# A change to a kernel

A Trainium2 kernel in raw Bass. Each change is traced through the code before it is run; then its result is given, and at the end why.

## The inputs

The reference program's inputs, by name, type and shape:

~~~text
x: float32 [16, 128, 256]
ctx_2048: float32 [16, 128, 256]
g_xattn: float32 [1]
g_ffn: float32 [1]
L0_xattn_gamma: float32 []
L0_ffn_gate_w: float32 [256, 768]
L0_ffn_up_w: float32 [256, 768]
L0_ffn_down_w: float32 [768, 256]
L0_ffn_gate_scale: float32 [768]
L0_ffn_up_scale: float32 [768]
L0_ffn_down_scale: float32 [256]
~~~

## The kernel

This version passes the check below. Parts that the changes do not touch are left out, as marked.

~~~python
import concourse.bass as bass
from concourse import mybir
from contextlib import ExitStack
NB = 16
D = 128
L = 256
NH = 8
DH = D // NH
# ... lines 9 to 17 stand in the diff
SLOTW = 32
I = 768
IT = I // P
HT = L // P
CH = 4
NCH = NB // CH
TOK = CH * P
EPS = 1e-5
E4M3_MIN_EXP = 2.0 ** -6
E4M3_MAGIC = 1.5 * 2.0 ** 20
def build(nc, x, ctx, g_xattn, g_ffn, gamma, gate_w, up_w, down_w, gate_scale, up_scale, down_scale, out):
    f32, f32r, bf16, f16, u32 = (mybir.dt.float32, mybir.dt.float32r, mybir.dt.bfloat16,
# ... lines 30 to 34 left out
    with es:
        def sb(name, shape, dt=f32):
            return es.enter_context(nc.sbuf_tensor(name, shape, dt))
        def sem(name):
# ... lines 39 to 68 stand in the diff
        rstd = sb("rstd", [P, NB])
        mhalf = sb("mhalf", [P, NB])
        gates = sb("gates", [P, 3])
        tanhs = sb("tanhs", [P, 2])
        c_att = sb("c_att", [P, 1])
        gs = sb("gs", [P, IT])
        us = sb("us", [P, IT])
        gs_half = sb("gs_half", [P, IT])
# ... lines 77 to 88 stand in the diff
        yo = sb("yo", [P, 2, L])
        o_sb = sb("o_sb", [P, 2, L])
# ... lines 91 to 97 stand in the diff
        w_in = sem("w_in")
        consts = sem("consts")
        ones_set = sem("ones_set")
        veps_ok = sem("veps_ok")
        rstd_ok = sem("rstd_ok")
# ... lines 103 to 112 stand in the diff
        max_ok = sem("max_ok")
        mt_ok = sem("mt_ok")
# ... lines 115 to 117 left out
        exp_ok = sem("exp_ok")
        vt_ok = sem("vt_ok")
# ... lines 120 to 131 stand in the diff
        pool_o = sem("pool_order")
        taken = sems("taken", 2)
        w_exp_ok = sem("w_exp_ok")
        w_ok = sem("w_ok")
# ... lines 136 to 147 left out
        o_ok = sem("o_ok")
        out_ok = sems("out_ok", 2)
# ... lines 150 to 153 left out
        block = es.enter_context(nc.Block())
        def has(i, k, off):
# ... lines 156 to 161 stand in the diff
            return i + (k + off) // RING, (k + off) % RING
        def steps(eng, step):
            for k in range(RING):
                step(0, k)
            with eng.Fori(1, NB // RING - 1) as i:
                for k in range(RING):
# ... lines 168 to 203 stand in the diff
                for part in range(MAXROWS):
# ... lines 205 to 238 stand in the diff
                    load_maxima(i, k, 1, 0)
# ... lines 240 to 292 stand in the diff
        def _(pool):
            n_pool = [0]
            def link(ins):
                n_pool[0] += 1
                ins.then_inc(pool_o, 1)
                pool.wait_ge(pool_o, n_pool[0])
            link(nc.gpsimd.memset(ident[:], 0.0))
            nc.gpsimd.affine_select(out=ident[:], in_=ident[:], compare_op=ALU.not_equal, fill=1.0, base=0,
# ... lines 301 to 363 stand in the diff
                                        mhalf[:, 0:CH], ALU.pow).then_inc(r2_ok, 1)
            def chunk(c, last):
                for it in range(IT):
                    n = IT * c + it
                    pool.wait_ge(fh_ok, n + 1)
                    nc.gpsimd.tensor_tensor(f_lo[:, it, :], fu[:, it % 2, :], f_hi[:, it, :].bitcast(f32),
                                            ALU.subtract).then_inc(fl_ok, 1)
# ... lines 371 to 381 stand in the diff
                r, s = rs(i, k, off)
                b = RING * r + s
                act.wait_ge(vt_ok, b + 1)
                act.wait_ge(ones_set, 1)
                if has(i, k, off - 2):
                    act.wait_ge(pv_ok, b - 1)
                src = ps[:, PS_M, 0:LT * P].rearrange("p (t h d) -> p t h d", t=LT, h=NH)
                nc.scalar.copy(v_t[:, s % 2, :, :, 1:1 + DH], src).then_inc(vt_sb, 1)
            v_out(0, 0, 0)
            def step(i, k):
                b = RING * i + k
                for p in range(4):
                    if has(i, k, 0):
                        act.wait_ge(st_ok, 4 * b + p + 1)
                        if p == 0 and has(i, k, -2):
                            act.wait_ge(pv_ok, b - 1)
                        bank = PS_ST + 2 * (p % 2)
                        nc.scalar.activation(p_t[:, k % 2, 2 * p:2 * p + 2, :], ps[:, bank:bank + 2, :], ACT.Exp,
                                             scale=DH ** -0.5).then_inc(exp_ok, 1)
                    if p == 1 and has(i, k, -1):
                        r, s = rs(i, k, -1)
# ... lines 403 to 410 stand in the diff
            steps(act, step)
            def chunk_high(c):
                act.wait_ge(t_ok, c + 1)
                nc.scalar.copy(x_t[:, 0], ps[:, PS_T:PS_T + HT, :]).then_inc(hi_ok, 1)
            chunk_high(0)
            def chunk(c, last):
                for it in range(IT):
                    n = IT * c + it
                    act.wait_ge(gu_ok, n + 1)
                    if it >= 2:
                        act.wait_ge(fu_ok, n - 1)
                    nc.scalar.activation(th[:, it % 2, :], ps[:, PS_GU + 2 * (it % 2), :], ACT.Tanh,
                                         scale=gs_half[:, it:it + 1]).then_inc(th_ok, 1)
                    act.wait_ge(fu_ok, n + 1)
                    nc.scalar.copy(f_hi[:, it, :], fu[:, it % 2, :]).then_inc(fh_ok, 1)
                if not last:
                    chunk_high(c + 1)
            act.wait_ge(coef_ok, 1)
            with act.Fori(0, NCH - 1) as c:
                chunk(c, False)
            chunk(NCH - 1, True)
        @block.vector
        def _(v):
            n_dve = [0]
            def link(ins):
# ... lines 436 to 482 stand in the diff
                    v.wait_ge(mt_ok, before)
                nc.vector.tensor_reduce(neg_max[:, quad, LT * h:LT * (h + 1)],
                                        ps[:, PS_S + h % 2, :].rearrange("p (t l) -> p t l", t=LT),
                                        axis=AX.X, op=ALU.max, negate=True).then_inc(max_ok, 1)
            def split_max(i, k, off, quad):
# ... lines 488 to 493 left out
                src = ps[0:QUAD * LT, PS_M, 0:P]
                nc.vector.tensor_copy(max_t[:, quad, 0, :], src).then_inc(mt_hi, 1)
                v.wait_ge(mt_hi, 2 * b + quad + 1)
                nc.vector.tensor_tensor(max_t[:, quad, 1, :], src, max_t[:, quad, 0, :],
                                        ALU.subtract).then_inc(mt_split, 1)
# ... lines 499 to 502 left out
            for idx in range(8, 12):
                reduce_max(idx, 1, idx % 4, 0)
                if idx == 9:
# ... lines 506 to 543 stand in the diff
                    v.wait_ge(n2_stats, CH * c + q + 1)
                    apart(v, 1)
                    nc.vector.bn_aggr(mv[:, q, :], stats[:, q, :]).then_inc(n2_aggr, 1)
                v.wait_ge(n2_aggr, CH * c + CH)
                nc.vector.tensor_scalar(veps[:, bass.ds(CH * c, CH)], mv[:, 0:CH, 1], EPS, None,
                                        ALU.add).then_inc(v2_ok, CH)
            def norm_apply(c):
# ... lines 551 to 553 left out
                for q in range(CH):
                    t = CH * c + q
                    nc.vector.tensor_scalar(xn2[:, q, :], x_sb[:, bass.ds(t, 1), :].rearrange("p a l -> p (a l)"),
                                            mv[:, q, 0:1], rstd[:, bass.ds(t, 1)],
                                            ALU.subtract, ALU.mult).then_inc(n2_ok, 1)
            def chunk_low(c):
                v.wait_ge(hi_ok, c + 1)
# ... lines 561 to 578 stand in the diff
                    nc.vector.scalar_tensor_tensor(ga[:, it % 2, :], th[:, it % 2, :], 1.0,
                                                   ps[:, PS_GU + 2 * (it % 2), :], ALU.add, ALU.mult).then_inc(ga_ok, 1)
                    v.wait_ge(ga_ok, n + 1)
                    if it >= 2 or not isinstance(c, int) or c > 0:
                        v.wait_ge(fl_ok, n - 1)
# ... lines 584 to 589 stand in the diff
                        norm_apply(c + 1)
                if not last:
                    chunk_low(c + 1)
                for q in range(CH):
                    t = CH * c + q
                    n = q % 2
                    v.wait_ge(y_ok, t + 1)
                    nc.vector.tensor_tensor(yo[:, n, :], ps[:, PS_Y + n, 0:L], ds_row[:], ALU.mult).then_inc(yo_ok, 1)
                    v.wait_ge(yo_ok, t + 1)
                    if q >= 2 or not isinstance(c, int) or c > 0:
                        v.wait_ge(out_ok[n], 16 * (2 * c + q // 2))
# ... lines 601 to 607 stand in the diff
        @block.tensor
        def _(pe):
            def scores(idx, r, s, h):
                if not isinstance(idx, int) or idx >= 2:
                    pe.wait_ge(max_ok, idx - 1)
                for t in range(LT):
                    last = nc.tensor.matmul(ps[:, PS_S + h % 2, L * t:L * (t + 1)],
                                            q_st[0:KS, s, h, P * t:P * (t + 1)], k_st[0:KS, s, h, :],
                                            start=True, stop=True)
                last.then_inc(s_ok, 1)
# ... lines 618 to 642 left out
            def transpose_ctx(i, k, off):
# ... lines 644 to 648 left out
                for t in range(LT):
                    last = nc.tensor.transpose(ps[:, PS_M, P * t:P * (t + 1)], ctx_t[:, s, P * t:P * (t + 1)], ident[:])
                last.then_inc(vt_ok, 1)
            def weighted(i, k, off, quad):
# ... lines 653 to 659 left out
                for t in range(LT):
                    for j in range(QUAD):
                        h = QUAD * quad + j
                        last = nc.tensor.matmul(ps[32 * j:32 * (j + 1), PS_U, L * quad:L * (quad + 1)],
                                                v_t[:, s % 2, t, h, :], p_t[:, s % 2, h, L * t:L * (t + 1)],
                                                start=(t == 0), stop=(t == LT - 1))
                if quad == 1:
# ... lines 667 to 678 stand in the diff
                    transpose_max(0, 0, 0, 1)
            pe.wait_ge(ones_set, 1)
            def step(i, k):
                b = RING * i + k
                for p in range(4):
                    if has(i, k, 0):
                        scores_t(i, k, p)
                    off = 1 if p < 2 else 2
# ... lines 687 to 693 stand in the diff
                    if p == 0 and has(i, k, 1):
                        transpose_max(i, k, 1, 0)
                    if p == 0 and has(i, k, -1):
                        weighted(i, k, -1, 1)
                    if p == 1 and has(i, k, 1):
                        transpose_ctx(i, k, 1)
                    if p == 2 and has(i, k, 1):
                        transpose_max(i, k, 1, 1)
                    if p == 2 and has(i, k, 0):
                        weighted(i, k, 0, 0)
            steps(pe, step)
            def transposes(c):
                pe.wait_ge(n2_ok, CH * (c + 1))
                for q in range(CH):
                    for ht in range(HT):
                        last = nc.tensor.transpose(ps[:, PS_T + ht, P * q:P * (q + 1)],
# ... lines 710 to 738 left out
            def chunk(c, last):
                gate_up(c)
                if not last:
                    transposes(c + 1)
                down(c)
# ... lines 744 to 767 left out
~~~

## The check

Each version is built for the chip and then run in the instruction-level simulator with its race detector on. The run must end, and the outputs must be finite and agree with the reference within bounds. A version can fail by a data race, a semaphore race, a deadlock, NaN or inf, wrong values, a read of memory that it has not written, or a refusal by the build. The simulator fills memory that was never written with NaN and refuses most reads of bytes that still belong to an earlier tile.

## Change 1, to the kernel above

~~~diff
--- before.py
+++ after.py
@@ -9,9 +9,13 @@
 P = 128
 LT = L // P
 NPART = 3
-Q_PART = [0, 0, 0, 1, 1, 2]
-K_PART = [0, 1, 2, 0, 1, 0]
-KS = DH * len(Q_PART)
+GB = P // DH
+NG = NB // GB
+HH = NH // 2
+NPROD = 6
+Q_RUNS = [(0, 3, 0, 0), (3, 2, 1, 0), (5, 1, 2, 0)]
+K_RUNS = [(0, 3, 0, 1), (3, 2, 0, 1), (5, 1, 0, 1)]
+KS = DH * NPROD
 MAXROWS = 2
 RING = 4
 QUAD = 4
@@ -39,30 +43,28 @@
             return es.enter_context(nc.semaphore(name))
         def sems(name, n=RING):
             return [sem(f"{name}{j}") for j in range(n)]
-        q_scr = nc.dram_tensor("q_scr", (NB, NPART, DH, NH, L), bf16, kind="Internal").ap()
-        k_scr = nc.dram_tensor("k_scr", (NB, NPART, DH, NH, L), bf16, kind="Internal").ap()
-        s_scr = nc.dram_tensor("s_scr", (NB, NH, L), f32, kind="Internal").ap()
-        r_scr = nc.dram_tensor("r_scr", (NB, NH, L), f32, kind="Internal").ap()
+        stacks = nc.dram_tensor("stacks", (NB, DH, NPROD, 2, NH, L), bf16, kind="Internal").ap()
+        u_scr = nc.dram_tensor("u_scr", (NB, QUAD, P // QUAD, 2, L), f32, kind="Internal").ap()
+        r_scr = nc.dram_tensor("r_scr", (NB, 2, QUAD, L), f32, kind="Internal").ap()
         ident = sb("ident", [P, P])
-        x_sb = sb("x_sb", [P, NB, L])
+        x_sb = sb("x_sb", [P, NG * NH, L])
+        c_sb = sb("c_sb", [P, NG * NH, L])
+        xn = sb("xn", [P, NH, L])
+        rest = sb("rest", [P, HH, L])
+        q_parts = sb("q_parts", [P, NPART, NH, L], bf16)
+        k_parts = sb("k_parts", [P, NPART, NH, L], bf16)
         ctx_t = sb("ctx_t", [P, RING, L])
-        xn = sb("xn", [P, 2, L])
-        rest = sb("rest", [P, L])
-        rest_v = sb("rest_v", [P, L])
-        q_parts = sb("q_parts", [P, 2, NPART, L], bf16)
-        k_parts = sb("k_parts", [P, 2, NPART, L], bf16)
-        q_st = sb("q_st", [P, RING, NH, L], bf16)
-        k_st = sb("k_st", [P, RING, NH, L], bf16)
+        st = sb("st", [P, RING, 2, NH, L], bf16)
+        q_st, k_st = st[:, :, 0], st[:, :, 1]
         neg_max = sb("neg_max", [P, 2, QUAD * LT])
         max_t = sb("max_t", [QUAD * LT, 2, MAXROWS, P], bf16)
         p_t = sb("p_t", [P, 2, NH, LT * L])
+        rest_v = p_t[:, 1, 0:2, :].rearrange("p a l -> p (a l)").rearrange("p (h l) -> p h l", h=HH)
         v_t = sb("v_t", [P, 2, LT, NH, SLOTW])
         u_sb = sb("u_sb", [P, 2, 2, L])
-        s_sp = sb("s_sp", [P, RING, NH * L // P])
-        r_sp = sb("r_sp", [P, RING, NH * L // P])
-        u_n = sb("u_n", [P, RING, L])
-        r_n = sb("r_n", [P, RING, L])
-        a_n = sb("a_n", [P, 2, L])
+        s_sp = sb("s_sp", [P, GB * NH * L // P])
+        r_sp = sb("r_sp", [P, GB * NH * L // P])
+        u_n, r_n = c_sb[:, 0:NH, :], c_sb[:, NH:2 * NH, :]
         stats = sb("stats", [P, NB, 6])
         mv = sb("mv", [P, NB, 2])
         veps = sb("veps", [P, NB])
@@ -77,12 +79,13 @@
         gus = sb("gus", [P, IT])
         ds_row = sb("ds_row", [P, L])
         w_raw = [sb("wg_raw", [P, HT, I]), sb("wu_raw", [P, HT, I]), sb("wd_raw", [P, IT, L])]
-        w_exp = [sb(f"w_exp{m}", [P, HT * I]) for m in range(2)]
+        w_exp = k_parts[:].rearrange("p c h l -> p (c h l)")[:, 0:2 * HT * I].bitcast(f32)
         wg = sb("wg", [P, HT, I], f16)
         wu = sb("wu", [P, HT, I], f16)
         wd = sb("wd", [P, IT, L], f32r)
-        xn2 = sb("xn2", [P, CH, L])
-        x_t = sb("x_t", [P, 2, HT, TOK], f16)
+        xn2 = xn[:, 0:CH, :]
+        x_t = q_parts[:].rearrange("p c h l -> p (c h l)")[:, 0:2 * HT * TOK].bitcast(f16).rearrange(
+            "p (a t n) -> p a t n", a=2, t=HT)
         th, ga, fu = (p_t[:, 0, 2 * m:2 * m + 2, :] for m in range(3))
         f_hi = sb("f_hi", [P, IT, TOK], f32r)
         f_lo = sb("f_lo", [P, IT, TOK], f32r)
@@ -91,7 +94,8 @@
         ps = es.enter_context(nc.psum_tensor("ps", [P, 8, 512], f32))
         PS_S, PS_ST, PS_U, PS_M = 0, 2, 6, 7
         PS_GU, PS_T, PS_Y = 0, 4, 6
-        x_in = sems("x_in", 5)
+        x_in = sems("x_in", 2 * NG)
+        c_in = sems("c_in", 2 * NG)
         ctx_in = sems("ctx_in")
         gates_in = sem("gates_in")
         scales_in = sem("scales_in")
@@ -103,10 +107,13 @@
         tanh_ok = sem("tanh_ok")
         coef_ok = sem("coef_ok")
         xn_ok = sem("xn_ok")
-        q_split = sem("q_split")
-        k_split = sem("k_split")
-        pre_split = sem("pre_split")
-        scr_out = sems("scr_out")
+        q_split0 = sem("q_split0")
+        q_split1 = sem("q_split1")
+        k_hi = sem("k_hi")
+        k_rest = sem("k_rest")
+        k_split0 = sem("k_split0")
+        k_split1 = sem("k_split1")
+        scr_out = sems("scr_out", 2 * NG)
         st_in = sems("st_in")
         mx_in = [sems(f"mx_in{q}_") for q in range(2)]
         s_ok = sem("s_ok")
@@ -120,12 +127,12 @@
         vt_sb = sem("vt_sb")
         pv_ok = sem("pv_ok")
         u_ok = sem("u_ok")
-        u_in = sems("u_in")
-        sum_out = sems("sum_out")
-        sum_in = sems("sum_in")
+        u_out = sems("u_out")
+        u_in = sems("u_in", NG)
+        sum_in = sems("sum_in", NG)
         rec_ok = sem("rec_ok")
-        rec_out = sems("rec_out")
-        rec_in = sems("rec_in")
+        rec_out = sems("rec_out", NG)
+        rec_in = sems("rec_in", NG)
         att_ok = sem("att_ok")
         x1_ok = sem("x1_ok")
         dve = sem("dve_order")
@@ -156,6 +163,8 @@
             return not isinstance(i, int) or 0 <= RING * i + k + off < NB
         def apart(eng, which):
             eng.sem_inc(taken[which], 1)
+        def first(i):
+            return isinstance(i, int) and i == 0
         def final(i):
             return isinstance(i, int) and i == NB // RING - 1
         def rs(i, k, off):
@@ -168,36 +177,31 @@
                     step(i, k)
             for k in range(RING):
                 step(NB // RING - 1, k)
-            for k in range(3):
-                step(NB // RING, k)
-        x_piece = [0, 1, 2, 2] + [3] * 4 + [4] * 8
-        pieces = [(0, 1), (1, 2), (2, 4), (4, 8), (8, 16)]
+            step(NB // RING, 0)
         @block.sync
         def _(sp):
             def load_ctx(b, slot):
-                sp.dma_start(ctx_t[:, slot, :], ctx[b]).then_inc(ctx_in[slot], 16)
-            def load_x(n):
-                lo, hi = pieces[n]
-                sp.dma_start(x_sb[:, lo:hi, :], x[lo:hi].rearrange("b p l -> p b l")).then_inc(x_in[n], 16)
-            def save_parts(i, k, off):
-                r, s = rs(i, k, off)
-                b = RING * r + s
-                for parts, scr in ((q_parts, q_scr), (k_parts, k_scr)):
-                    for part in range(NPART):
-                        dst = scr[bass.ds(b, 1), part].rearrange("a d h l -> h (a d) l")
-                        sp.dma_start(dst, parts[:, s % 2, part, :]).then_inc(scr_out[s], 16)
-            def load_stacks(i, k, off):
-                r, s = rs(i, k, off)
-                b = RING * r + s
-                sp.wait_ge(scr_out[s], 96 * (r + 1))
-                for c, part in enumerate(Q_PART):
-                    src = q_scr[bass.ds(b, 1), part].rearrange("a d h l -> (a d) h l")
-                    sp.dma_start(q_st[DH * c:DH * (c + 1), s], src).then_inc(st_in[s], 16)
-                row = 0
-                for n in (3, 2, 1):
-                    src = k_scr[bass.ds(b, 1), 0:n].rearrange("a c d h l -> (a c d) h l")
-                    sp.dma_start(k_st[row:row + n * DH, s], src).then_inc(st_in[s], 16)
-                    row += n * DH
+                sp.dma_start(ctx_t[:, slot, :], ctx[bass.ds(b, 1)].rearrange("a p l -> (a p) l")
+                             ).then_inc(ctx_in[slot], 16)
+            def load_half(src, dst, done, n):
+                g = n // 2
+                for h in range(HH * (n % 2), HH * (n % 2 + 1)):
+                    sp.dma_start(dst[:, NH * g + h, :], src[GB * g:GB * (g + 1), DH * h:DH * (h + 1), :]
+                                 ).then_inc(done[n], 16)
+            def save_half(n, parts, m, runs):
+                g, h = n // 2, HH * (n % 2)
+                dst = stacks[GB * g:GB * (g + 1), :, :, m, h:h + HH, :].rearrange("b d c h l -> (b d) c (h l)")
+                for c, count, part, step in runs:
+                    src = parts[:, part:part + (count if step else 1), h:h + HH, :].rearrange("p c h l -> p c (h l)")
+                    if not step:
+                        src = src.broadcast_to([P, count, HH * L])
+                    sp.dma_start(dst[:, c:c + count, :], src).then_inc(scr_out[n], 16)
+            def load_stacks(b, i, s):
+                if isinstance(b, int):
+                    sp.wait_ge(scr_out[2 * (b // GB)], 96)
+                    sp.wait_ge(scr_out[2 * (b // GB) + 1], 96)
+                sp.dma_start(st[0:KS, s], stacks[bass.ds(b, 1)].rearrange("a d c m h l -> (a d c) m h l")
+                             ).then_inc(st_in[s], 16)
             def load_maxima(i, k, off, quad):
                 r, s = rs(i, k, off)
                 sp.wait_ge(mt_split, 2 * (RING * r + s) + quad + 1)
@@ -205,34 +209,51 @@
                     dst = q_st[KS + part:KS + part + 1, s, QUAD * quad:QUAD * (quad + 1)]
                     sp.dma_start(dst.rearrange("p h l -> p (h l)"),
                                  max_t[:, quad, part, :]).then_inc(mx_in[quad][s], 16)
-            load_x(0)
-            load_ctx(0, 0)
-            load_x(1)
-            load_ctx(1, 1)
+            load_half(ctx, c_sb, c_in, 0)
+            load_half(x, x_sb, x_in, 0)
+            load_half(ctx, c_sb, c_in, 1)
+            load_half(x, x_sb, x_in, 1)
             for dst, src in ((gates[:, 0:1], g_xattn), (gates[:, 1:2], g_ffn), (gates[:, 2:3], gamma)):
                 sp.dma_start(dst, src.rearrange("(a c) -> a c", c=1).broadcast_to([P, 1])).then_inc(gates_in, 16)
-            load_x(2)
-            load_ctx(2, 2)
-            load_ctx(3, 3)
-            for b in range(2):
-                sp.wait_ge(pre_split, b + 1)
-                save_parts(0, b, 0)
-                load_stacks(0, b, 0)
-            load_x(3)
-            load_x(4)
-            sp.dma_start(gs[:], gate_scale.rearrange("(t p) -> p t", p=P), allow_slow_non_contiguous=True).then_inc(scales_in, 16)
-            sp.dma_start(us[:], up_scale.rearrange("(t p) -> p t", p=P), allow_slow_non_contiguous=True).then_inc(scales_in, 16)
-            sp.dma_start(ds_row[:], down_scale.rearrange("(a c) -> a c", a=1).broadcast_to([P, L])).then_inc(scales_in, 16)
-            for b in range(2, RING):
-                sp.wait_ge(q_split, b - 1)
-                sp.wait_ge(k_split, b - 1)
-                save_parts(0, b, 0)
-                if b == 2:
-                    load_stacks(0, b, 0)
+            load_ctx(0, 0)
+            for n in range(2):
+                sp.wait_ge(q_split0, n + 1)
+                save_half(n, q_parts, 0, Q_RUNS)
+                sp.wait_ge(k_split0, n + 1)
+                save_half(n, k_parts, 1, K_RUNS)
+            for b in range(3):
+                load_stacks(b, 0, b)
+                load_ctx(b + 1, b + 1)
+            load_half(ctx, c_sb, c_in, 2)
+            load_half(ctx, c_sb, c_in, 3)
+            load_half(x, x_sb, x_in, 2)
+            load_half(x, x_sb, x_in, 3)
             load_maxima(0, 0, 0, 0)
             load_maxima(0, 0, 0, 1)
-            for dst, src in ((w_raw[0], gate_w), (w_raw[1], up_w), (w_raw[2], down_w)):
-                sp.dma_start(dst[:], src.rearrange("(t p) n -> p t n", p=P)).then_inc(w_in, 16)
+            def save_second(n):
+                sp.wait_ge(k_split1, n - 1)
+                save_half(n, k_parts, 1, K_RUNS)
+                sp.wait_ge(q_split1, n - 1)
+                save_half(n, q_parts, 0, Q_RUNS)
+            def load_sums(g):
+                for b in range(GB * g, GB * (g + 1)):
+                    sp.wait_ge(u_out[b % RING], 16 * (b // RING + 1))
+                u = u_scr[GB * g:GB * (g + 1)]
+                for half in range(2):
+                    sp.dma_start(s_sp[64 * half:64 * (half + 1), :], u[:, :, 0, half, :]).then_inc(sum_in[g], 16)
+                for half in range(2):
+                    for j in range(QUAD):
+                        sp.dma_start(u_n[:, QUAD * half + j, :], u[:, j, 1:1 + DH, half, :]).then_inc(u_in[g], 16)
+            def load_reciprocals(g):
+                sp.wait_ge(rec_ok, g + 1)
+                r = r_scr[GB * g:GB * (g + 1)]
+                for half in range(2):
+                    sp.dma_start(r[:, half].rearrange("b j l -> b (j l)"), r_sp[64 * half:64 * (half + 1), :]
+                                 ).then_inc(rec_out[g], 16)
+                sp.wait_ge(rec_out[g], 32)
+                src = r.rearrange("b f j l -> b (f j l)")
+                src = src.rearrange("b (a n) -> b a n", a=1).broadcast_to([GB, DH, NH * L])
+                sp.dma_start(r_n.rearrange("p h l -> p (h l)"), src).then_inc(rec_in[g], 16)
             def step(i, k):
                 b = RING * i + k
                 if has(i, k, 1):
@@ -240,53 +261,48 @@
                 if has(i, k, -1):
                     r, s = rs(i, k, -1)
                     sp.wait_ge(u_ok, b)
-                    src = u_sb[:, s % 2]
-                    for j in range(QUAD):
-                        for half in range(2):
-                            h = QUAD * half + j
-                            sp.dma_start(u_n[DH * h:DH * (h + 1), s, :],
-                                         src[32 * j + 1:32 * j + 1 + DH, half, :]).then_inc(u_in[s], 16)
-                        sp.dma_start(s_scr[bass.ds(b - 1, 1)].rearrange("a (f j) l -> (a j) f l", j=QUAD)[j:j + 1],
-                                     src[32 * j:32 * j + 1]).then_inc(sum_out[s], 16)
+                    sp.dma_start(u_scr[bass.ds(b - 1, 1)].rearrange("a j r f l -> (a j r) (f l)"),
+                                 u_sb[:, s % 2].rearrange("p f l -> p (f l)")).then_inc(u_out[s], 16)
                 if has(i, k, 4):
                     sp.wait_ge(vt_ok, b + 1)
-                    if not isinstance(i, int) or b >= 2:
-                        sp.wait_ge(k_split, b - 1)
-                    sp.dma_start(ctx_t[:, k, :], ctx[bass.ds(b + 4, 1)].rearrange("a p l -> (a p) l")
-                                 ).then_inc(ctx_in[k], 16)
+                    load_ctx(b + 4, k)
                 if has(i, k, 3):
                     if has(i, k, -1):
                         sp.wait_ge(st_ok, 4 * b)
-                    load_stacks(i, k, 3)
-                if has(i, k, -2):
-                    r, s = rs(i, k, -2)
-                    sp.wait_ge(rec_ok, b - 1)
-                    sp.dma_start(r_scr[bass.ds(b - 2, 1)].rearrange("a h (c w) -> (a h c) w", w=NH * L // P),
-                                 r_sp[:, s, :]).then_inc(rec_out[s], 16)
+                    load_stacks(b + 3, i, (k + 3) % RING)
                 if has(i, k, 1):
                     load_maxima(i, k, 1, 1)
-                if has(i, k, -1):
-                    r, s = rs(i, k, -1)
-                    sp.wait_ge(sum_out[s], 64 * (r + 1))
-                    sp.dma_start(s_sp[:, s, :], s_scr[bass.ds(b - 1, 1)].rearrange("a h (c w) -> (a h c) w", w=NH * L // P)
-                                 ).then_inc(sum_in[s], 16)
-                if has(i, k, -2):
-                    r, s = rs(i, k, -2)
-                    sp.wait_ge(rec_out[s], 16 * (r + 1))
-                    for h in range(NH):
-                        sp.dma_start(r_n[DH * h:DH * (h + 1), s, :],
-                                     r_scr[bass.ds(b - 2, 1), h].broadcast_to([DH, L])).then_inc(rec_in[s], 16)
-                if has(i, k, 4):
-                    sp.wait_ge(q_split, b + 3)
-                    sp.wait_ge(k_split, b + 3)
-                    save_parts(i, k, 4)
+                if first(i):
+                    if k == 0:
+                        for dst, src in ((w_raw[0], gate_w), (w_raw[1], up_w), (w_raw[2], down_w)):
+                            sp.dma_start(dst[:], src.rearrange("(t p) n -> p t n", p=P)).then_inc(w_in, 16)
+                        sp.dma_start(gs[:], gate_scale.rearrange("(t p) -> p t", p=P),
+                                     allow_slow_non_contiguous=True).then_inc(scales_in, 16)
+                        sp.dma_start(us[:], up_scale.rearrange("(t p) -> p t", p=P),
+                                     allow_slow_non_contiguous=True).then_inc(scales_in, 16)
+                        sp.dma_start(ds_row[:], down_scale.rearrange("(a c) -> a c", a=1).broadcast_to([P, L])
+                                     ).then_inc(scales_in, 16)
+                    if k == SAVE_AT[0]:
+                        save_second(2)
+                    if k == SAVE_AT[1]:
+                        save_second(3)
+                        sp.wait_ge(scr_out[2], 96)
+                        sp.wait_ge(scr_out[3], 96)
+                if final(i) and k == 0:
+                    load_sums(0)
+                if final(i) and k == 1:
+                    load_reciprocals(0)
+            SAVE_AT = (2, 3)
             steps(sp, step)
-            def store(b, n):
-                sp.wait_ge(o_ok, b + 1)
-                sp.dma_start(out[bass.ds(b, 1)].rearrange("a p l -> (a p) l"), o_sb[:, n, :]).then_inc(out_ok[n], 16)
-            with sp.Fori(0, NB // 2) as j:
-                for n in range(2):
-                    store(2 * j + n, n)
+            load_sums(1)
+            load_reciprocals(1)
+            def store(g, h, n, done):
+                sp.wait_ge(o_ok, done + 1)
+                sp.dma_start(out[GB * g:GB * (g + 1), bass.ds(DH * h, DH), :], o_sb[:, n, :]).then_inc(out_ok[n], 16)
+            for g in range(NG):
+                with sp.Fori(0, NH // 2) as j:
+                    for n in range(2):
+                        store(g, 2 * j + n, n, NH * g + 2 * j + n)
             for n in range(2):
                 sp.wait_ge(out_ok[n], 16 * (NB // 2))
         @block.gpsimd
@@ -301,63 +317,58 @@
                                     pattern=[[-1, P]], channel_multiplier=1).then_inc(consts, 1)
             nc.gpsimd.memset(mhalf[:], -0.5).then_inc(consts, 1)
             pool.wait_ge(consts, 2)
-            for n in range(len(pieces)):
-                lo, hi = pieces[n]
-                if n == 2:
-                    pool.wait_ge(rstd_ok, 2)
-                    link(nc.gpsimd.memset(k_st[KS:KS + 32, :, :, :], 1.0))
-                    link(nc.gpsimd.memset(v_t[:].rearrange("p a t h c -> p (a t h c)"), 0.0))
-                    nc.gpsimd.memset(v_t[:].rearrange("p a t h c -> p (a t h) c")[:, :, 0:1], 1.0).then_inc(ones_set, 1)
-                    pool.wait_ge(ones_set, 1)
-                pool.wait_ge(veps_ok, hi)
-                nc.gpsimd.tensor_tensor(rstd[:, lo:hi], veps[:, lo:hi], mhalf[:, lo:hi], ALU.pow).then_inc(rstd_ok, hi - lo)
-            chain = sem("split_order")
-            CH_STEP = 6
-            def split(src, parts, n, done):
-                apart(pool, 0)
-                nc.gpsimd.tensor_scalar(parts[:, 0, :], src, 1.0, 0.0, ALU.mult, ALU.add).then_inc(chain, 1)
-                pool.wait_ge(chain, n + 1)
-                nc.gpsimd.tensor_tensor(rest[:], src, parts[:, 0, :], ALU.subtract).then_inc(chain, 1)
-                pool.wait_ge(chain, n + 2)
-                apart(pool, 0)
-                nc.gpsimd.tensor_scalar(parts[:, 1, :], rest[:], 1.0, 0.0, ALU.mult, ALU.add).then_inc(chain, 1)
-                pool.wait_ge(chain, n + 3)
-                nc.gpsimd.tensor_tensor(parts[:, 2, :], rest[:], parts[:, 1, :], ALU.subtract).then_inc(done, 1)
-            def split_batch(i, k, off):
-                r, s = rs(i, k, off)
-                b = RING * r + s
-                pool.wait_ge(xn_ok, b + 1)
-                r2, s2 = rs(i, k, off - 2)
-                pool.wait_ge(scr_out[s2], 96 * (r2 + 1))
-                split(xn[:, s % 2, :], q_parts[:, s % 2], CH_STEP * (b - 2), q_split)
-                pool.wait_ge(ctx_in[s], 16 * (r + 1))
-                pool.wait_ge(q_split, b - 1)
-                split(ctx_t[:, s, :], k_parts[:, s % 2], CH_STEP * (b - 2) + 3, k_split)
-                pool.wait_ge(k_split, b - 1)
-            split_batch(0, 2, 0)
-            split_batch(0, 3, 0)
-            def step(i, k):
-                b = RING * i + k
-                if has(i, k, -3):
-                    r, s = rs(i, k, -3)
-                    pool.wait_ge(u_in[s], 128 * (r + 1))
-                    pool.wait_ge(rec_in[s], 128 * (r + 1))
-                    if has(i, k, -5):
-                        pool.wait_ge(x1_ok, b - 4)
-                    nc.gpsimd.tensor_tensor(a_n[:, s % 2, :], u_n[:, s, :], r_n[:, s, :], ALU.mult).then_inc(att_ok, 1)
-                if has(i, k, 4):
-                    split_batch(i, k, 4)
-            def round_weights(m):
+            def rstd_half(n):
+                pool.wait_ge(veps_ok, n + 1)
+                at = slice(HH * n, HH * (n + 1))
+                nc.gpsimd.tensor_tensor(rstd[:, at], veps[:, at], mhalf[:, at], ALU.pow).then_inc(rstd_ok, 1)
+            def heads(n):
+                return slice(HH * (n % 2), HH * (n % 2 + 1))
+            def flat(ap):
+                return ap.rearrange("p h l -> p (h l)")
+            for n in range(2):
+                k, part = flat(c_sb[:, HH * n:HH * (n + 1), :]), k_parts[:, :, heads(n), :]
+                pool.wait_ge(c_in[n], 16 * HH)
+                pool.wait_ge(k_hi, 2 * n + 1)
+                if n:
+                    pool.wait_ge(k_split0, n)
+                nc.gpsimd.tensor_tensor(flat(rest[:]), k, flat(part[:, 0]), ALU.subtract).then_inc(k_rest, 1)
+                rstd_half(n)
+                pool.wait_ge(k_hi, 2 * n + 2)
+                nc.gpsimd.tensor_tensor(flat(part[:, 2]), flat(rest[:]), flat(part[:, 1]), ALU.subtract).then_inc(k_split0, 1)
+            pool.wait_ge(rstd_ok, 2)
+            pool.wait_ge(k_split0, 2)
+            for s in range(RING):
+                link(nc.gpsimd.memset(flat(k_st[KS:KS + 32, s]), 1.0))
+            link(nc.gpsimd.memset(v_t[:].rearrange("p a t h c -> p (a t h c)"), 0.0))
+            nc.gpsimd.memset(v_t[:].rearrange("p a t h c -> p (a t h) c")[:, :, 0:1], 1.0).then_inc(ones_set, 1)
+            pool.wait_ge(ones_set, 1)
+            def split(src, part, done, count):
+                link(nc.gpsimd.tensor_scalar(flat(part[:, 0]), src, 1.0, 0.0, ALU.mult, ALU.add))
+                link(nc.gpsimd.tensor_tensor(flat(rest[:]), src, flat(part[:, 0]), ALU.subtract))
+                link(nc.gpsimd.tensor_scalar(flat(part[:, 1]), flat(rest[:]), 1.0, 0.0, ALU.mult, ALU.add))
+                nc.gpsimd.tensor_tensor(flat(part[:, 2]), flat(rest[:]), flat(part[:, 1]),
+                                        ALU.subtract).then_inc(done, 1)
+                pool.wait_ge(done, count)
+            for n in (2, 3):
+                pool.wait_ge(c_in[n], 16 * HH)
+                pool.wait_ge(scr_out[n - 2], 96)
+                split(flat(c_sb[:, HH * n:HH * (n + 1), :]), k_parts[:, :, heads(n), :], k_split1, n - 1)
+                rstd_half(n)
+                pool.wait_ge(xn_ok, HH * (n + 1))
+                split(flat(xn[:, heads(n), :]), q_parts[:, :, heads(n), :], q_split1, n - 1)
+            for m, w in enumerate((wg, wu, wd)):
                 raw = w_raw[m][:].rearrange("p t n -> p (t n)")
-                dst = (wg, wu, wd)[m][:].rearrange("p t n -> p (t n)")
                 pool.wait_ge(w_exp_ok, m + 1)
-                link(nc.gpsimd.tensor_tensor(raw, raw, w_exp[m % 2][:], ALU.add))
-                nc.gpsimd.tensor_tensor(dst, raw, w_exp[m % 2][:], ALU.subtract).then_inc(w_ok, 1)
-            def step_with_weights(i, k):
-                step(i, k)
-                if final(i) and k < 3:
-                    round_weights(k)
-            steps(pool, step_with_weights)
+                link(nc.gpsimd.tensor_tensor(raw, raw, w_exp, ALU.add))
+                nc.gpsimd.tensor_tensor(w[:].rearrange("p t n -> p (t n)"), raw, w_exp,
+                                        ALU.subtract).then_inc(w_ok, 1)
+            def attention(g):
+                pool.wait_ge(u_in[g], 128)
+                pool.wait_ge(rec_in[g], 16)
+                for n in range(2):
+                    u = flat(u_n[:, heads(n), :])
+                    nc.gpsimd.tensor_tensor(u, u, flat(r_n[:, heads(n), :]), ALU.mult).then_inc(att_ok, 1)
+            attention(0)
             def rstd_chunk(c):
                 pool.wait_ge(v2_ok, CH * (c + 1))
                 nc.gpsimd.tensor_tensor(rstd[:, bass.ds(CH * c, CH)], veps[:, bass.ds(CH * c, CH)],
@@ -371,11 +382,18 @@
                     if it == 2 and not last:
                         rstd_chunk(c + 1)
             rstd_chunk(0)
+            attention(1)
             with pool.Fori(0, NCH - 1) as c:
                 chunk(c, False)
             chunk(NCH - 1, True)
         @block.scalar
         def _(act):
+            for n in range(2):
+                at = slice(HH * n, HH * (n + 1))
+                act.wait_ge(c_in[n], 16 * HH)
+                nc.scalar.copy(k_parts[:, 0, at, :], c_sb[:, at, :]).then_inc(k_hi, 1)
+                act.wait_ge(k_rest, n + 1)
+                nc.scalar.copy(k_parts[:, 1, at, :], rest[:]).then_inc(k_hi, 1)
             act.wait_ge(gates_in, 48)
             nc.scalar.activation(tanhs[:], gates[:, 0:2], ACT.Tanh).then_inc(tanh_ok, 1)
             def v_out(i, k, off):
@@ -403,8 +421,7 @@
                         act.wait_ge(pv_ok, b)
                         if has(i, k, -3):
                             r3, s3 = rs(i, k, -3)
-                            act.wait_ge(u_in[s3], 128 * (r3 + 1))
-                            act.wait_ge(sum_out[s3], 64 * (r3 + 1))
+                            act.wait_ge(u_out[s3], 16 * (r3 + 1))
                         nc.scalar.copy(u_sb[:, s % 2].rearrange("p f l -> p (f l)"), ps[:, PS_U, :]).then_inc(u_ok, 1)
                     if p == 2 and has(i, k, 1):
                         v_out(i, k, 1)
@@ -436,47 +453,47 @@
                 n_dve[0] += 1
                 ins.then_inc(dve, 1)
                 v.wait_ge(dve, n_dve[0])
-            def stats_of(lo, hi):
-                for b in range(lo, hi):
-                    last = nc.vector.bn_stats(stats[:, b, :], x_sb[:, b, :])
+            def stats_half(n):
+                tiles = range(HH * n, HH * (n + 1))
+                v.wait_ge(x_in[n], 16 * HH)
+                for t in tiles:
+                    last = nc.vector.bn_stats(stats[:, t, :], x_sb[:, t, :])
                 link(last)
-                for b in range(lo, hi):
-                    last = nc.vector.bn_aggr(mv[:, b, :], stats[:, b, :])
+                for t in tiles:
+                    last = nc.vector.bn_aggr(mv[:, t, :], stats[:, t, :])
                 link(last)
-                nc.vector.tensor_scalar(veps[:, lo:hi], mv[:, lo:hi, 1], EPS, None, ALU.add).then_inc(veps_ok, hi - lo)
-            def normalise(b, n):
-                v.wait_ge(rstd_ok, b + 1)
-                nc.vector.tensor_scalar(xn[:, n, :], x_sb[:, bass.ds(b, 1), :].rearrange("p a l -> p (a l)"),
-                                        mv[:, bass.ds(b, 1), 0], rstd[:, bass.ds(b, 1)],
-                                        ALU.subtract, ALU.mult).then_inc(xn_ok, 1)
-            def split_first(src, parts):
-                link(nc.vector.tensor_copy(parts[:, 0, :], src))
-                link(nc.vector.tensor_tensor(rest_v[:], src, parts[:, 0, :], ALU.subtract))
-                link(nc.vector.tensor_copy(parts[:, 1, :], rest_v[:]))
-                link(nc.vector.tensor_tensor(parts[:, 2, :], rest_v[:], parts[:, 1, :], ALU.subtract))
-            for b in range(2):
-                v.wait_ge(x_in[b], 16)
-                stats_of(b, b + 1)
-                v.wait_ge(ctx_in[b], 16)
-                split_first(ctx_t[:, b, :], k_parts[:, b])
-                normalise(b, b)
-                v.wait_ge(xn_ok, b + 1)
-                split_first(xn[:, b, :], q_parts[:, b])
-                v.sem_inc(pre_split, 1)
-            for n in range(2, 5):
-                lo, hi = pieces[n]
-                v.wait_ge(x_in[n], 16)
-                stats_of(lo, hi)
-                if n == 2:
-                    normalise(2, 0)
-                    normalise(3, 1)
+                at = slice(HH * n, HH * (n + 1))
+                nc.vector.tensor_scalar(veps[:, at], mv[:, at, 1], EPS, None, ALU.add).then_inc(veps_ok, 1)
+            def normalise_half(n):
+                v.wait_ge(rstd_ok, n + 1)
+                if n >= 2:
+                    v.wait_ge(q_split0, n - 1)
+                for t in range(HH * n, HH * (n + 1)):
+                    nc.vector.tensor_scalar(xn[:, t % NH, :], x_sb[:, t, :], mv[:, t, 0:1], rstd[:, t:t + 1],
+                                            ALU.subtract, ALU.mult).then_inc(xn_ok, 1)
+            def split_half(n):
+                at = slice(HH * n, HH * (n + 1))
+                v.wait_ge(xn_ok, HH * (n + 1))
+                link(nc.vector.tensor_copy(q_parts[:, 0, at, :], xn[:, at, :]))
+                link(nc.vector.tensor_tensor(rest_v, xn[:, at, :], q_parts[:, 0, at, :], ALU.subtract))
+                link(nc.vector.tensor_copy(q_parts[:, 1, at, :], rest_v))
+                nc.vector.tensor_tensor(q_parts[:, 2, at, :], rest_v, q_parts[:, 1, at, :],
+                                        ALU.subtract).then_inc(q_split0, 1)
+            stats_half(0)
+            normalise_half(0)
+            stats_half(1)
+            split_half(0)
+            normalise_half(1)
+            v.wait_ge(q_split0, 1)
+            split_half(1)
             v.wait_ge(tanh_ok, 1)
-            v.wait_ge(scales_in, 48)
-            nc.vector.tensor_tensor(c_att[:], tanhs[:, 0:1], gates[:, 2:3], ALU.mult)
-            nc.vector.tensor_scalar(ds_row[:], ds_row[:], tanhs[:, 1:2], None, ALU.mult)
-            nc.vector.tensor_scalar(gs_half[:], gs[:], 0.5, None, ALU.mult).then_inc(coef_ok, 1)
-            v.wait_ge(coef_ok, 1)
-            link(nc.vector.tensor_tensor(gus[:], gs_half[:], us[:], ALU.mult))
+            link(nc.vector.tensor_tensor(c_att[:], tanhs[:, 0:1], gates[:, 2:3], ALU.mult))
+            def coefficients():
+                v.wait_ge(scales_in, 48)
+                nc.vector.tensor_scalar(ds_row[:], ds_row[:], tanhs[:, 1:2], None, ALU.mult)
+                nc.vector.tensor_scalar(gs_half[:], gs[:], 0.5, None, ALU.mult).then_inc(coef_ok, 1)
+                v.wait_ge(coef_ok, 1)
+                link(nc.vector.tensor_tensor(gus[:], gs_half[:], us[:], ALU.mult))
             def reduce_max(n, before, h, quad):
                 v.wait_ge(s_ok, n + 1)
                 if h == 0 and before is not None:
@@ -506,38 +523,36 @@
                     split_max(0, 0, 0, 1)
             def step(i, k):
                 b = RING * i + k
-                if has(i, k, 4):
-                    v.wait_ge(q_split, b + 1)
-                    normalise(b + 4, k % 2)
                 for n in range(8):
                     if has(i, k, 1 if n < 4 else 2):
                         reduce_max(8 * b + 12 + n, 2 * b + 2 + n // 4, n % 4, 1 if n < 4 else 0)
                     if n == 1 and has(i, k, 1):
                         split_max(i, k, 1, 0)
-                    if n == 2 and has(i, k, -2):
-                        r, s = rs(i, k, -2)
-                        v.wait_ge(sum_in[s], 16 * (r + 1))
-                        nc.vector.reciprocal(r_sp[:, s, :], s_sp[:, s, :]).then_inc(rec_ok, 1)
-                    if n == 3 and has(i, k, -3):
-                        r, s = rs(i, k, -3)
-                        v.wait_ge(att_ok, b - 2)
-                        xb = x_sb[:, bass.ds(b - 3, 1), :].rearrange("p a l -> p (a l)")
-                        nc.vector.scalar_tensor_tensor(xb, a_n[:, s % 2, :], c_att[:, 0:1], xb,
-                                                       ALU.mult, ALU.add).then_inc(x1_ok, 1)
                     if n == 5 and has(i, k, 1):
                         split_max(i, k, 1, 1)
             def binades(m):
                 raw = w_raw[m][:].rearrange("p t n -> p (t n)")
-                if m == 2:
-                    v.wait_ge(w_ok, 1)
-                link(nc.vector.tensor_scalar(w_exp[m % 2][:].bitcast(u32), raw.bitcast(u32), 0x7F800000, None,
+                if m:
+                    v.wait_ge(w_ok, m)
+                link(nc.vector.tensor_scalar(w_exp.bitcast(u32), raw.bitcast(u32), 0x7F800000, None,
                                              ALU.bitwise_and))
-                nc.vector.tensor_scalar(w_exp[m % 2][:], w_exp[m % 2][:], E4M3_MIN_EXP, E4M3_MAGIC,
+                nc.vector.tensor_scalar(w_exp, w_exp, E4M3_MIN_EXP, E4M3_MAGIC,
                                         ALU.max, ALU.mult).then_inc(w_exp_ok, 1)
+            def reciprocals(g):
+                v.wait_ge(sum_in[g], 32)
+                if g:
+                    v.wait_ge(rec_out[g - 1], 32)
+                nc.vector.reciprocal(r_sp[:], s_sp[:]).then_inc(rec_ok, 1)
+            def add_attention(g, n):
+                v.wait_ge(att_ok, 2 * g + n + 1)
+                at = slice(HH * n, HH * (n + 1))
+                xh = x_sb[:, NH * g + HH * n:NH * g + HH * (n + 1), :].rearrange("p h l -> p (h l)")
+                nc.vector.scalar_tensor_tensor(xh, u_n[:, at, :].rearrange("p h l -> p (h l)"), c_att[:, 0:1], xh,
+                                               ALU.mult, ALU.add).then_inc(x1_ok, 1)
             def norm_chunk(c):
+                v.wait_ge(x1_ok, c + 1)
                 for q in range(CH):
                     t = CH * c + q
-                    v.wait_ge(x1_ok, t + 1)
                     nc.vector.bn_stats(stats[:, q, :], x_sb[:, bass.ds(t, 1), :].rearrange("p a l -> p (a l)")
                                        ).then_inc(n2_stats, 1)
                 for q in range(CH):
@@ -561,18 +576,36 @@
                 nc.vector.tensor_tensor(x_t[:, 1], ps[:, PS_T:PS_T + HT, :], x_t[:, 0],
                                         ALU.subtract).then_inc(lo_ok, 1)
             def step_v(i, k):
-                if final(i) and k == 0:
-                    v.wait_ge(w_in, 48)
-                    binades(0)
-                    binades(1)
-                if final(i) and k == 2:
-                    binades(2)
+                if first(i):
+                    if k == 0:
+                        stats_half(2)
+                        stats_half(3)
+                    if k == 1:
+                        normalise_half(2)
+                        normalise_half(3)
+                    if k == 3:
+                        coefficients()
+                if final(i):
+                    if k == 0:
+                        v.wait_ge(w_in, 48)
+                        v.wait_ge(scr_out[2], 96)
+                        v.wait_ge(scr_out[3], 96)
+                        binades(0)
+                    if k == 1:
+                        reciprocals(0)
+                        binades(1)
+                    if k == 2:
+                        binades(2)
+                    if k == 3:
+                        add_attention(0, 0)
+                        add_attention(0, 1)
                 step(i, k)
             steps(v, step_v)
             norm_chunk(0)
             norm_apply(0)
             chunk_low(0)
-            def chunk(c, last):
+            reciprocals(1)
+            def chunk(c, last, second=False):
                 for it in range(IT):
                     n = IT * c + it
                     v.wait_ge(th_ok, n + 1)
@@ -584,6 +617,8 @@
                     nc.vector.scalar_tensor_tensor(fu[:, it % 2, :], ps[:, PS_GU + 2 * (it % 2) + 1, :],
                                                    gus[:, it:it + 1], ga[:, it % 2, :],
                                                    ALU.mult, ALU.mult).then_inc(fu_ok, 1)
+                    if second and it in (4, 5):
+                        add_attention(1, it - 4)
                     if it == 1 and not last:
                         norm_chunk(c + 1)
                     if it == 3 and not last:
@@ -601,7 +636,7 @@
                     nc.vector.tensor_tensor(o_sb[:, n, :], yo[:, n, :],
                                             x_sb[:, bass.ds(t, 1), :].rearrange("p a l -> p (a l)"),
                                             ALU.add).then_inc(o_ok, 1)
-            chunk(0, False)
+            chunk(0, False, True)
             with v.Fori(1, NCH - 1) as c:
                 chunk(c, False)
             chunk(NCH - 1, True)
@@ -667,12 +702,12 @@
                     last.then_inc(pv_ok, 1)
             pe.wait_ge(consts, 2)
             transpose_ctx(0, 0, 0)
-            pe.wait_ge(st_in[0], 144)
+            pe.wait_ge(st_in[0], 16)
             for idx in range(8):
                 scores(idx, 0, 0, idx)
                 if idx == 5:
                     transpose_max(0, 0, 0, 0)
-            pe.wait_ge(st_in[1], 144)
+            pe.wait_ge(st_in[1], 16)
             for idx in range(8, 12):
                 scores(idx, 0, 1, idx - 8)
                 if idx == 9:
@@ -687,7 +722,7 @@
                     if has(i, k, off):
                         r, s = rs(i, k, off)
                         if p == 2:
-                            pe.wait_ge(st_in[s], 144 * (r + 1))
+                            pe.wait_ge(st_in[s], 16 * (r + 1))
                         for m in range(2):
                             n = 2 * p + m
                             scores(8 * b + 12 + n, r, s, (n + 4) % 8)
~~~

### Trace

1. The hunks in order.
 - Constants: `GB`=8, `NG`=2, `HH`=4, `NPROD`=6, and the runs; `KS` stays 16·6=96.
 - Scratch and SBUF: `stacks`, `u_scr`, `r_scr`; `x_sb` is regrouped; `c_sb` is new; `q_st`/`k_st` become views of `st`; `rest_v` a view of `p_t`; `u_n`, `r_n` views of `c_sb`; `a_n` goes.
 - `w_exp`, `xn2`, `x_t` become views of `k_parts`, `xn`, `q_parts`.
 - Semaphores: `x_in`, `c_in`, `k_hi`, `k_rest`, the split semaphores, `scr_out`, `u_out`, and per-group `u_in`, `sum_in`, `rec_out`, `rec_in`.
 - `steps`: the tail is one step, (4,0).
 - Sync: half loads and saves, `load_sums`, `load_reciprocals`, grouped stores.
 - Pool: first halves share the k split with scalar; then `split`, the weights, `attention`.
 - Scalar: `k_hi` copies; the `u_out` wait.
 - Vector: half statistics and splits, `coefficients`, `reciprocals`, `add_attention`.
 - Tensor: `st_in` thresholds go from 144 to 16.

2. Does SBUF fit? In KiB: `x_sb` 16, `c_sb` 16, `xn` 8, `rest` 4, parts 24, `ctx_t` 4, `st` 32, `p_t` 32, `v_t` 4, `u_sb` 4, sums 1, `max_t` 1, raw weights 18, rounded weights 12, `f_hi`/`f_lo` 24, `yo`/`o_sb` 4, `ds_row` 1, `ident` 0.5. That is 205.5 KiB, 210432 bytes. Small tensors: 384+128+192+64+12+8+4+96=888. The total is 211320 against about 208 KiB (224 less the 16 KiB descriptor scratch, per the Trainium skill's SBUF page). It fits by about 1,500 bytes, before any padding.

3. Are the stack rows right? `Q_RUNS` gives parts 0,0,0,1,1,2 and `K_RUNS` 0,1,2,0,1,0, the old lists. Rows are now d·6+c on both operands, so the contraction pairs correctly. Each half makes six DMAs, matching `scr_out` 96. The load is one DMA, matching 16·(r+1). Ones and maxima use rows from 96 up, while `st[0:KS, s]` stops at 95.

4. Can a stack be loaded before it is saved? Python-integer trips wait on `scr_out`. Looped trips load batches 7 to 14. Batch 7 is in group 0, whose waits ran in the prologue; batches 8 and up follow `sp.wait_ge(scr_out[2], 96)` and `[3]` at trip (0,3). These are ordered. Slot reuse keeps `sp.wait_ge(st_ok, 4 * b)`.

5. First k split. Scalar writes part 0 (`k_hi` 1), Pool writes `rest` (`k_rest` 1), scalar writes part 1 (`k_hi` 2), Pool writes part 2 (`k_split0` 1). For n=1 Pool has already waited for `k_hi` 2, so scalar's read of `rest` is finished. The vector q split waits `xn_ok` 4 then 8; `rest_v` in `p_t[:, 1]` is next overwritten by the exponent of batch 1, behind `q_split0` 2, save, load and scores. Both are closed.

6. Second halves: is there a cycle? Vector at (0,1) writes four tiles (`xn_ok` 12), then waits `rstd_ok` 4. Pool for n=2 needs only `c_in[2]`, `scr_out[0]`, `veps_ok` 3 and `xn_ok` 12, then, after `c_in[3]`, `scr_out[1]` and the k split of n=3, reaches `rstd_half(3)`. Pool for n=3 ends on `xn_ok` 16, which vector now supplies. Sync waits for `q_split1` 1 at (0,2) and 2 at (0,3), both behind vector's (0,1). No cycle. Overwriting `xn[:, 4:8]` waits `q_split0` 2, and overwriting the parts waits `scr_out[n - 2]`.

7. The overlays. `w_exp` needs 3072 of 6144 bf16 elements, and vector waits `scr_out[2]`, `[3]` at (3,0). `x_t` and `xn2` come later in the vector chain. `binades(m)` waits `w_ok` m, Pool waits `w_exp_ok` m+1.

8. Sums. `u_scr[b, j, 0, half]` is the sum for head 4·half+j; 8·4·256 = 64·128 elements go to `s_sp`. `r_scr` order (half, j, l) equals the head order of `r_n`. Counts: `sum_in` 32, `u_in` 8·16=128, `rec_out` 32, `rec_in` 16. A next use of a `u_out` slot follows scalar's wait for the earlier one, so the thresholds are unambiguous.

9. Reuse of `u_n` between groups. In group 0 sync fills `u_n` at (3,0). Pool multiplies in place in `attention(0)`: `nc.gpsimd.tensor_tensor(u, u, ...)`, incrementing `att_ok`. Vector reads it at (3,3) in `add_attention(0, 0)` and `(0, 1)`, incrementing `x1_ok`. After step (4,0), sync runs `load_sums(1)`, whose DMAs write `u_n[:, QUAD * half + j, :]` again, the same `c_sb[:, 0:8]` bytes. What makes sync wait for those reads? `load_sums` contains only `sp.wait_ge(u_out[b % RING], 16 * (b // RING + 1))`, for b 8 to 15.

10. Could `u_out[3]` at 64 imply it? Batch 15 is stored after `u_ok` 16, after `pv_ok` 16, after its exponents and scores. Its maxima come from vector trip (3,2), where `has(3, 2, 1)` holds. At (3,3) `has(3, 3, 1)` tests 16 < 16 and is false, so that trip contains only the two `add_attention` calls. No printed chain from (3,3) reaches batch 15's scores, exponents or weighted sum. The waits in `scores_t` and `weighted` are left out and cannot be judged. Nor do sync's printed lines wait on `att_ok` or `x1_ok`.

11. Could `load_reciprocals(0)` cover it? It waits `rec_ok` 1, raised at (3,1), before the add, and then `rec_out[0]`; `rec_in[0]` starts Pool's product rather than following it. `rec_ok` 2 comes from `reciprocals(1)` after the adds, protecting `r_n`, but it is waited only after `load_sums(1)` has issued its `u_n` writes. Pool reaches `attention(0)` only after rounding all three weights, which makes real overlap plausible. The second group's DMAs are unordered against Pool's read-write and vector's read.

12. Remaining places. `s_sp` reuse is closed by `rec_ok` 1, `r_sp` by `rec_out[g - 1]`. Chunk c needs tiles 4c to 4c+3, exactly half c, so `x1_ok` c+1 fits. `add_attention(1, ·)` precedes `norm_chunk(2)`. Stores write distinct output regions.

13. Weighing: one fault stands, the missing order before `load_sums(1)` overwrites `u_n`. It is absent on every schedule, so the race detector should report it; wrong values could only follow from it. No earlier build, deadlock or unwritten-read fault appears in printed lines. The forecast is a data race on the `c_sb` bytes behind `u_n`.

Verdict before the run: it fails with a data race (chance of passing: 7 in 100).

### Result

The version failed with a data race.

~~~text
RaceCondition: Single-core race (core 0)
WRITE(c_sb) without proper synchronization with prior op READ(c_sb) which is DVE instruction #264, but this WRITE is only synchronized with DVE instructions through #263. The current op is SDMA packets on HWDGE queue of SP (qSPDynamicHW) engines 0,1,2,3,4,5,6,7 (#192 on engine 0).
Prior Instruction I-1592 : DVE TensorScalarPtr wait:S[att_ok]>=1 out=[dt.float32@x_sb_set:[[4096, 128], [1, 1024]]] in=[dt.float32@c_sb_set:[[4096, 128], [1, 1024]], dt.float32@c_att_set:[[1, 128], [1, 1]], dt.float32@x_sb_set:[[4096, 128], [1, 1024]]] op0=AluOpType.mult reverse0=False op1=AluOpType.add reverse1=False apply_transpose=False is_tensor_scalar_addr=False is_scalar_tensor_tensor=True is_tensor_tensor_scan=False negate_second_output=False  update:S[x1_ok]++1
Current Instruction I-421 :  SP DMACopy out=[dt.float32@c_sb_set:[[4096, 128], [1, 1], [1, 256]]] in=[dt.float32@u_scr_set+524800:[[65536, 8], [512, 16], [1, 256]]] queue=qSPDynamicHW mode=Copy oob_is_err=True cce_op=AluOpType.bypass single_packet=False ant_dge_precooked=False  update:S[u_in1]+=16
~~~

## Trying a fix

Step 9 found this. Current I-421 is the `load_sums(1)` store into `u_n` in `c_sb`, raising `u_in1`; prior I-1592, DVE #264, is `add_attention(0, 0)`, waiting `att_ok` 1. Sync is ordered only through #263. It must wait for both group-0 adds, `x1_ok` 2, before those stores.

~~~diff
--- before.py
+++ after.py
@@ -242,4 +242,6 @@
                 for half in range(2):
                     sp.dma_start(s_sp[64 * half:64 * (half + 1), :], u[:, :, 0, half, :]).then_inc(sum_in[g], 16)
+                if g:
+                    sp.wait_ge(x1_ok, 2 * g)
                 for half in range(2):
                     for j in range(QUAD):
~~~

The two group-0 adds raise `x1_ok` to 2, and each follows Pool's in-place product through `att_ok`, so the wait orders both engines' uses before the new `u_n` stores. The third increment needs `u_in[1]` and therefore follows the wait. No cycle appears: the adds need only group-0 loads, issued at (3,0) and (3,1). Space is unchanged. A second fault hidden by the first remains the main risk, so a pass is likely, not certain. Chance of passing: 85 in 100.

The patched version passed the check.

The pass confirms that ordering the group 1 `u_n` stores behind `x1_ok` 2 cures the race and that the check finds no second fault behind it; the patched version was not run on a chip. It gives up overlap of those stores with the group 0 product and adds, while the `s_sp` loads stay ahead. The forecast's "need only group-0 loads" is false: Pool also waits for `w_exp_ok`, hence for the weight loads of trip (0,0). `r_n` was already behind `rec_ok` 2.

## Why change 1 failed

The deciding rule, from the message, is that a DMA write needs proper synchronization with an engine's earlier read of the same bytes. Before the change `u_n` had one slot per ring place. When sync refilled batch b-5's slot at step b, its `rec_ok` wait of step b-1 had already ordered it behind vector's add at step b-2, which follows `att_ok` b-4.

A chip is exposed too. The Trainium skill's overview page says that engines synchronize only through semaphores and calls unsynced access a real hazard. Group 1 data could enter group 0's residual (not run).

The trace in hindsight. The forecast was right, and steps 9 to 11 decided it. Step 10 is wrong in one detail that does not change the forecast: it puts all of batch 15's maxima at (3,2). Its quad 0 maxima are reduced at (3,1), by n 4 to 7 under `has(3, 1, 2)`, and only the quad 1 reductions and both `split_max` calls fall at (3,2). The last link is still at (3,2), before the adds.

Step 10 left the waits in `scores_t` and `weighted` open. The message settles them, since it shows sync ordered only up to the instruction before the add. The overlap with Pool's product, also named in step 11, is not in the message. The patched version covers it, because `x1_ok` 2 follows `att_ok` 2.

To carry over. When per-batch buffers become one buffer reused per group, find the last uses of the first group's data on every engine and check that the queue refilling the buffer is ordered behind them, by their own semaphore or by a later one that follows them, as `rec_ok` 2 does for `r_n`. A wait for the data source to be ready is not enough by itself, unless what it waits for follows those last uses.
